# A change to a kernel

A Trainium2 kernel in raw Bass. Each change is traced through the code before it is run; then its result is given, and at the end why.

## The inputs

From the reference program:

~~~python
kernel_name = 'mk_adj_preln_d4_adj_r2_0ea17b'
~~~

The reference program's inputs, by name, type and shape:

~~~text
x: float32 [8, 1024, 128]
adj: float32 [8, 1024, 1024]
nodemask: float32 [8, 1024]
L0_gnn_epsilon: float32 []
L0_gnn_W1: float32 [128, 512]
L0_gnn_b1: float32 [512]
L0_gnn_rms_weight: float32 [512]
L0_gnn_W2: float32 [512, 128]
L0_gnn_b2: float32 [128]
L1_gnn_W_rel: float32 [128, 128]
L1_gnn_b_rel: float32 [128]
L1_gnn_W_root: float32 [128, 128]
L1_gnn_ln_gamma: float32 [128]
L1_gnn_ln_beta: float32 [128]
L2_gnn_weight: float32 [128, 128]
L2_gnn_bias: float32 [128]
L3_gnn_weight: float32 [5, 128, 128]
L3_gnn_w_ih: float32 [384, 128]
L3_gnn_w_hh: float32 [384, 128]
L3_gnn_b_ih: float32 [384]
L3_gnn_b_hh: float32 [384]
~~~

## The kernel

This version passes the check below. Parts that the changes do not touch are left out, as marked.

~~~python
from contextlib import ExitStack
import concourse.bass as bass
from concourse import mybir
ALU = mybir.AluOpType
ACT = mybir.ActivationFunctionType
F32 = mybir.dt.float32
F32R = mybir.dt.float32r
F16 = mybir.dt.float16
BF16 = mybir.dt.bfloat16
F8 = mybir.dt.float8e4
U16 = mybir.dt.uint16
P = 128
EPS_LN = 1e-5
EPS_RMS = 1e-6
HSCALE = 1024.0
AHEAD = {"gru": 0, "front": 1, "next": 2}
HEAD_ADJ = 4
SP_ORDER = [
    "front adj 4, front adj 5, front adj 6, front adj 7, next adj 0, gru mask, gru store 0",
    "gru store 1, next adj 1, next adj 2, next adj 3, next x",
]
PE_ORDER = [
    "gru agg 0 0 0, front adj 4 0, front adj 4 1, gru agg 0 0 1, front adj 5 0, front adj 5 1",
    "gru agg 0 1 0, gru agg 0 1 1, front adj 6 0, front adj 6 1, gru hn 0 0, gru r 0 0",
    "gru z 0 0, gru in 0 0, front adj 7 0, front adj 7 1, gru hn 0 1, gru r 0 1",
    "front turn0 0, gru z 0 1, front turn0 1, front gather 0 0 0, front gather 0 0 1",
    "gru hT 0 0, gru in 0 1, front gather 0 0 2, front gather 0 0 3, front gather 0 1 0",
    "front gather 0 1 1, front gather 0 1 2, front gather 0 1 3, gru agg 1 0 0, gru agg 1 0 1",
    "front mlp1 0, gru hT 0 1, gru hn 1 0, front mlp1 1, gru agg 1 1 0, gru agg 1 1 1",
    "front mlp1 2, gru r 1 0, front mlp1 3, front hidT 0, gru z 1 0, gru in 1 0, gru hn 1 1",
    "front hidT 1, front mlp1 4, gru r 1 1, front mlp1 5, gru z 1 1, front mlp2 0",
    "front hidT 2, gru hT 1 0, gru in 1 1, front hidT 3, front mlp1 6, gru agg 2 0 0",
    "front mlp1 7, gru agg 2 0 1, gru hT 1 1, front mlpT 0, front mlp2 1, front hidT 4",
    "gru agg 2 1 0, front hidT 5, gru agg 2 1 1, front mlpT 1, front mlp2 2, front hidT 6",
    "gru hn 2 0, gru r 2 0, front hidT 7, gru z 2 0, gru in 2 0, front mlpT 2, front mlp2 3",
    "gru hn 2 1, front mlpT 3, gru r 2 1, gru z 2 1, gru hT 2 0, gru in 2 1, gru agg 3 0 0",
    "gru agg 3 0 1, gru hT 2 1, gru hn 3 0, gru agg 3 1 0, gru agg 3 1 1, gru r 3 0",
    "gru z 3 0, gru in 3 0, front turn1 0, front turn1 1, gru hn 3 1, gru r 3 1, gru z 3 1",
    "front gather 1 0 0, front gather 1 0 1, gru hT 3 0, gru in 3 1, front gather 1 0 2",
    "front gather 1 0 3, gru agg 4 0 0, front gather 1 1 0, gru agg 4 0 1, gru hT 3 1",
    "front gather 1 1 1, front gather 1 1 2, gru agg 4 1 0, gru agg 4 1 1, front gather 1 1 3",
    "front conv 1 0, front conv 1 1, front convT 1 0, front convT 1 1, gru hn 4 0, gru r 4 0",
    "gru z 4 0, gru in 4 0, gru hn 4 1, gru r 4 1, gru z 4 1, gru in 4 1, gru hT 4 0",
    "front gather 2 0 0, front gather 2 0 1, front gather 2 0 2, front gather 2 0 3",
    "gru hT 4 1, front gather 2 1 0, front gather 2 1 1, front gather 2 1 2",
    "front gather 2 1 3, front conv 2 0, front conv 2 1, front convT 2 0, front convT 2 1",
    "next adj 0 0, next adj 0 1, next adj 1 0, next adj 1 1, next adj 2 0, next adj 2 1",
    "next adj 3 0, next adj 3 1, front h0T 0, front h0T 1",
]
ACT_ORDER = [
    "front adj 4 0, front adj 4 1, front adj 5 0, front adj 5 1, gru agg 0 0, front adj 6 0",
    "front adj 6 1, gru agg 0 1, gru r 0 0, front input 0, front adj 7 0, front adj 7 1",
    "gru z 0 0, gru 1-z 0 0, gru n 0 0, gru r 0 1, gru hT 0 0, gru z 0 1, gru 1-z 0 1",
    "gru n 0 1, front gather 0 0, front gather 0 1, gru hT 0 1, front square 0",
    "front square 1, gru agg 1 0, front sigmoid 0, front sigmoid 1, gru agg 1 1",
    "front square 2, gru r 1 0, front hidT 0, front square 3, gru z 1 0, gru 1-z 1 0",
    "front hidT 1, front sigmoid 2, gru n 1 0, front square 4, gru r 1 1, front square 5",
    "front sigmoid 3, front hidT 2, gru hT 1 0, front mlp2 0, gru z 1 1, gru 1-z 1 1",
    "front hidT 3, gru n 1 1, front square 6, front sigmoid 4, front square 7, gru hT 1 1",
    "front sigmoid 5, front mlp2 1, front hidT 4, front sigmoid 6, front hidT 5",
    "front sigmoid 7, gru agg 2 0, front hidT 6, gru agg 2 1, front mlp2 2, gru r 2 0",
    "front hidT 7, gru z 2 0, gru 1-z 2 0, gru n 2 0, front mlp2 3, gru r 2 1, gru hT 2 0",
    "gru z 2 1, gru 1-z 2 1, gru n 2 1, gru hT 2 1, front relu1, gru agg 3 0, gru r 3 0",
    "gru agg 3 1, gru z 3 0, front input 1, gru 1-z 3 0, front turn1 0, gru n 3 0",
    "front turn1 1, gru r 3 1, gru hT 3 0, gru z 3 1, gru 1-z 3 1, gru n 3 1, gru hT 3 1",
    "front gather 1 0, gru agg 4 0, front gather 1 1, front conv 1 0, gru agg 4 1",
    "front conv 1 1, gru r 4 0, gru z 4 0, gru 1-z 4 0, gru n 4 0, gru r 4 1, front input 2",
    "gru z 4 1, gru 1-z 4 1, gru n 4 1, front gather 2 0, front gather 2 1, front conv 2 0",
    "front conv 2 1, next adj 0 0, next adj 0 1, next adj 1 0, next adj 1 1, next adj 2 0",
    "next adj 2 1, front h0relu 0, front h0relu 1, next adj 3 0, next adj 3 1, front h0n 0",
    "front h0n 1, front h0T 0, front h0T 1",
]
DVE_ORDER = [
    "front edge 4, front stats 0, front adj 4 0, front adj 4 1, front var 0, front edge 5",
    "front adj 5 0, front adj 5 1, front norm 0, gru agg 0 0, front adj 6 0, front adj 6 1",
    "gru agg 0 1, front edge 6, gru rhn 0 0, front input 0, front adj 7 0, front adj 7 1",
    "gru narg 0 0, front edge 7, front turn0 0, gru zn 0 0, gru h 0 0, gru rhn 0 1",
    "front turn0 1, gru hT 0 0, gru narg 0 1, gru zn 0 1, gru h 0 1, front sum 0",
    "front gather 0 0, front sum 1, front gather 0 1, front mlp1 0, gru hT 0 1, front mlp1 1",
    "front msq 0, front rms 0, gru agg 1 0, front rms 1, front mlp1 2, gru agg 1 1",
    "front mlp1 3, gru rhn 1 0, front hidT 0, front msq 1, gru narg 1 0, front rms 2",
    "front mlp1 4, front hidT 1, front mlp1 5, gru zn 1 0, front rms 3, front msq 2",
    "gru h 1 0, gru rhn 1 1, front hidT 2, gru hT 1 0, gru narg 1 1, front rms 4",
    "front mlp1 6, gru zn 1 1, front hidT 3, gru h 1 1, front mlp1 7, front rms 5",
    "front mlpT 0, front msq 3, gru hT 1 1, front rms 6, front hidT 4, front hidT 5",
    "front rms 7, front mlpT 1, gru agg 2 0, front hidT 6, gru agg 2 1, gru rhn 2 0",
# ... lines 87 to 93 left out
    "gru narg 4 0, front norm 3, gru zn 4 0, gru h 4 0, front input 2, gru rhn 4 1",
    "gru narg 4 1, gru hT 4 0, gru zn 4 1, gru h 4 1, front gather 2 0, gru hT 4 1",
    "front gather 2 1, front convT 2 0, front convT 2 1, next edge 0, front stats 4",
    "next adj 0 0, next adj 0 1, next edge 1, front var 4, next adj 1 0, next adj 1 1",
    "next edge 2, front norm 4, next adj 2 0, next adj 2 1, next edge 3, next adj 3 0",
    "next adj 3 1, front h0n 0, front h0n 1",
]
POOL_ORDER = [
    "front power 0, gru zh 0 0, gru zh 0 1, gru split 1 0, front rms 0, gru split 1 1",
# ... lines 103 to 107 left out
    "front split 0 0, front split 0 1",
]
def adj_preln_kernel(nc, t_in, out):
    x, adj, nodemask = t_in["x"], t_in["adj"], t_in["nodemask"]
    B, N, D = x.shape
    H = t_in["W1"].shape[1]
    L = t_in["WlT"].shape[0]
    KT = N // P
    HB = H // P
    CH = 512
    NC = N // CH
    TC = CH // P
# ... lines 120 to 122 left out
    with ctx:
        def sb(name, shape, dt):
            return ctx.enter_context(nc.sbuf_tensor(name, shape, dt))
        def pb(name):
            return ctx.enter_context(nc.psum_tensor(name, [P, CH], F32))
        per = {}
        def sem(name, per_graph):
            s = ctx.enter_context(nc.semaphore(name))
            per[s.name] = per_graph
            return s
        def nth(signal, g, k):
            value = g * per[signal.name] + k
            return max(value, 0) if isinstance(value, int) else value
        def held(eng, value):
            return value if isinstance(value, int) else eng.to_reg(value)
        adjT_hi = sb("adjT_hi", [P, KT, N], F32R)
        adjT_lo = sb("adjT_lo", [P, KT, N], F32R)
        edges_next = sb("edges_next", [P, KT, N], F8)
        edges = sb("edges", [P, KT, N], F8)
        adj_rows = sb("adj_rows", [P, 2, N], F32)
        xf = sb("xf", [P, KT, D], F32)
        xg = sb("xg", [P, KT, D], F32)
        fn_hi = sb("fn_hi", [P, KT, D], F32R)
        fn_lo = sb("fn_lo", [P, KT, D], F32R)
# ... lines 147 to 163 left out
        NB = H + HB * D + 3 * D + G3
# ... lines 165 to 171 left out
        cols = sb("cols", [P, 16], F32)
        mask = sb("mask", [P, KT], F32)
        stats = sb("stats", [P, KT, 6], F32)
# ... lines 175 to 188 left out
        R_IH, R_L = NB, NB + G3
        O_W1, O_W2, O_REL = 0, H, H + HB * D
        O_ROOT, O_L2 = O_REL + D, O_REL + 2 * D
        O_HH, O_G = O_REL + 3 * D, NB
        def w(o, n=P):
            return w_hi[:, o:o + n], w_lo[:, o:o + n]
        B2, BREL, BL2, BIR, BIZ, BIN, BHR, BHZ, BHN, EPSC, BR, BZ, NEG_BZ = range(13)
        def col(k):
            return cols[:, k:k + 1]
        bank = [pb(f"bank{i}") for i in range(8)]
        P_R, P_Z, P_HN, P_IN = bank[0], bank[1], bank[2], bank[3]
        P_S = bank[4:6]
        P_T = bank[0:2]
        P_F = bank[6:8]
# ... lines 203 to 208 left out
        setup_done = sem("setup_done", 0)
        adj_in = [sem(f"adj_in{i}", 16 * KT // 2) for i in range(2)]
        x_in = sem("x_in", 16)
        mask_in = sem("mask_in", 16)
        out_stored = sem("out_stored", 32)
        adj_turned = sem("adj_turned", 2 * KT)
        adj_hi_done = sem("adj_hi_done", 2 * KT)
        adj_lo_done = sem("adj_lo_done", 2 * KT)
        edges_done = sem("edges_done", KT)
        edges_taken = sem("edges_taken", 1)
        bn_done = sem("bn_done", 5)
# ... lines 220 to 232 left out
        ag_done = sem("ag_done", 6)
# ... lines 234 to 255 left out
        x3_done = sem("x3_done", 2)
# ... lines 257 to 260 left out
        h_new = sem("h_new", 2 * L + 2)
# ... lines 262 to 277 left out
        def run(eng, order, stages, prepare=lambda: None):
            steps = [step.split() for line in order for step in line.split(", ")]
            def go(g, parts):
                for part, name, *k in steps:
                    if part in parts:
                        stages[name](g + AHEAD[part], *map(int, k))
            go(-2, ("next",))
            prepare()
            go(-1, ("front", "next"))
            go(0, ("gru", "front", "next"))
            with eng.Fori(1, B - 2) as g:
                go(g, ("gru", "front", "next"))
            go(B - 2, ("gru", "front"))
            go(B - 1, ("gru",))
        @block.sync
        def _(sp):
            def load_x(f):
                count = held(sp, nth(x3_done, f, 0))
                sp.wait_ge(setup_done, 1)
                sp.wait_ge(x3_done, count)
                sp.dma_start(xf[:, :, :], x[f, :, :].rearrange("(t p) d -> p t d", p=P)
                             ).then_inc(x_in, 16)
            def load_adj(f, t):
                count = held(sp, nth(adj_turned, f, 2 * t - 2))
                sp.wait_ge(setup_done, 1)
                sp.wait_ge(adj_turned, count)
                count = held(sp, nth(edges_done, f, t - 1))
                sp.wait_ge(setup_done, 1)
                sp.wait_ge(edges_done, count)
                sp.dma_start(adj_rows[:, t % 2, :], adj[f, t * P:(t + 1) * P, :]
                             ).then_inc(adj_in[t % 2], 16)
            def load_mask(g):
                count = held(sp, nth(out_done, g, 0))
                sp.wait_ge(setup_done, 1)
                sp.wait_ge(out_done, count)
                sp.dma_start(mask[:, :], nodemask[g, :, :]).then_inc(mask_in, 16)
            def store(g, c):
                count = held(sp, nth(out_done, g, c + 1))
                sp.wait_ge(setup_done, 1)
                sp.wait_ge(out_done, count)
                sp.dma_start(out[g, c * CH:(c + 1) * CH, :].rearrange("(t p) d -> p t d", p=P),
                             xg[:, c * TC:(c + 1) * TC, :]).then_inc(out_stored, 16)
            run(sp, SP_ORDER, {"x": load_x, "adj": load_adj, "mask": load_mask, "store": store})
            sp.wait_ge(out_stored, nth(out_stored, B, 0))
        N_WLOADS = 16 * 18
        @block.tensor
        def _(pe):
            def product(ps, weight, moving, start, stop):
                (wh, wl), (mh, ml) = weight, moving
                pe.matmul(ps, wh, mh, start=start, stop=False)
                pe.matmul(ps, wl, mh, start=False, stop=False)
                return pe.matmul(ps, wh, ml, start=False, stop=stop)
            def turn(ps, tiles):
                for j, tile in enumerate(tiles):
                    last = pe.transpose(ps[:, j * P:(j + 1) * P], tile, ident[:, :])
                return last
            def adj_turn(f, t, q):
                pe.wait_ge(adj_in[t % 2], nth(adj_in[t % 2], f, 16 * (t // 2 + 1)))
                if t == 0:
                    pe.wait_ge(x3_done, nth(x3_done, f, q + 1 - 2))
                if t == HEAD_ADJ:
                    pe.wait_ge(h_new, nth(h_new, f, q + 1 - 12))
                pe.wait_ge(adj_lo_done, nth(adj_lo_done, f, 2 * t + q - 1))
                turn(P_F[q], [adj_rows[:, t % 2, (4 * q + j) * P:(4 * q + j + 1) * P]
                              for j in range(4)]).then_inc(adj_turned, 1)
            def h_turn0(f, c):
                pe.wait_ge(normed, nth(normed, f, 1))
                pe.wait_ge(adj_lo_done, nth(adj_lo_done, f, 2 * (KT - 1) + c + 1))
                turn(P_F[c], [c1[:, c * TC + j, :] for j in range(TC)]).then_inc(fn_turned, 1)
            def gather(f, layer, c, quarter):
                pe.wait_ge(fn_lo_done, nth(fn_lo_done, f, layer + 1))
                if layer == 0:
                    pe.wait_ge(adj_lo_done, nth(adj_lo_done, f, 2 * KT))
                    pe.wait_ge(ehT_done, nth(ehT_done, f, c + 1))
                if layer == 1:
                    pe.wait_ge(hT_lo_done, nth(hT_lo_done, f, c + 1))
                if layer == 2:
                    pe.wait_ge(x2_done, nth(x2_done, f, c + 1))
                cs = slice(c * CH, (c + 1) * CH)
                for m in range(quarter * KT // 4, (quarter + 1) * KT // 4):
                    last = product(P_F[c][:, :], (fn_hi[:, m, :], fn_lo[:, m, :]),
                                   (adjT_hi[:, m, cs], adjT_lo[:, m, cs]),
                                   start=(m == 0), stop=(m == KT - 1))
                if quarter == 3:
                    last.then_inc(ag_done, 1)
            def mlp1(f, t):
                if t == 0:
                    pe.wait_ge(w_lo_done, 1)
# ... lines 366 to 372 left out
            def hid_turn(f, t):
                pe.wait_ge(x1_done, nth(x1_done, f, t // 2 - 1))
                pe.wait_ge(silu_done, nth(silu_done, f, t + 1))
                pe.wait_ge(hidT_lo_done, nth(hidT_lo_done, f, t))
                turn(P_F[1], [hid[:, t % 4, b * P:(b + 1) * P] for b in range(HB)]
                     ).then_inc(hid_turned, 1)
# ... lines 379 to 388 left out
            def mlp_turn(f, v):
                pe.wait_ge(mlp_biased, nth(mlp_biased, f, v + 1))
                pe.wait_ge(hidT_lo_done, nth(hidT_lo_done, f, min(2 * v + 4, KT)))
                pe.wait_ge(x1_done, nth(x1_done, f, v))
                turn(P_F[1], [mlp_outT[:, j * P:(j + 1) * P] for j in range(2)]).then_inc(mlp_turned, 1)
            def h_turn1(f, c):
                pe.wait_ge(affine, nth(affine, f, 1))
                pe.wait_ge(x1_done, nth(x1_done, f, 4))
                turn(P_F[c], [c2[:, c * TC + j, :] for j in range(TC)]).then_inc(fn_turned, 1)
            def conv(f, layer, c):
                cs = slice(c * CH, (c + 1) * CH)
                pe.wait_ge(ag_lo_done, nth(ag_lo_done, f, 2 * layer + 1 + c))
# ... lines 401 to 407 left out
            def conv_turn(f, layer, c):
                pe.wait_ge(conv_biased, nth(conv_biased, f, 2 * layer - 2 + c + 1))
                turn(P_F[c], [conv_outT[:, (c * TC + j) * P:(c * TC + j + 1) * P]
                              for j in range(TC)]).then_inc(conv_turned, 1)
            def h0_turn(f, c):
                pe.wait_ge(hr_done, nth(hr_done, f, c + 1))
                if isinstance(f, int) and f == B - 1:
                    pe.wait_ge(x3_done, nth(x3_done, f, c + 1))
                else:
                    pe.wait_ge(adj_lo_done, nth(adj_lo_done, f + 1, 2 * HEAD_ADJ - 1 + c))
                turn(P_F[c], [c1[:, c * TC + j, :] for j in range(TC)]).then_inc(h0_turned, 1)
            def gru_gather(g, s, half, c):
                if s == 0 and half == 0 and c == 0:
                    count = held(pe, nth(edges_taken, g, 1))
                    pe.wait_ge(setup_done, 1)
                    pe.wait_ge(edges_taken, count)
                count = held(pe, nth(gn_lo_done, g, 2 * s + half + 1))
                pe.wait_ge(setup_done, 1)
                pe.wait_ge(gn_lo_done, count)
                for m in range(half * TC, (half + 1) * TC):
                    for part in (gn_hi, gn_lo):
                        last = pe.matmul(P_S[c][:, :], part[:, m, :],
                                         edges[:, m, c * CH:(c + 1) * CH],
                                         start=(m == 0 and part is gn_hi),
                                         stop=(m == KT - 1 and part is gn_lo))
                if half == 1:
                    last.then_inc(s_done, 1)
            def state(c):
                cs = slice(c * CH, (c + 1) * CH)
                return h_hi[:, cs], h_lo[:, cs]
            def arrived(c):
                cs = slice(c * CH, (c + 1) * CH)
                return s_hi[:, cs], s_lo[:, cs]
            def gate_hn(g, s, c):
                i = 2 * s + c
                pe.wait_ge(h_lo_done, nth(h_lo_done, g, i + 1))
                pe.wait_ge(rhn_done, nth(rhn_done, g, i))
                product(P_HN[:, :], w(O_HH + 2 * D), state(c), True, True).then_inc(gate_done, 1)
# ... lines 446 to 454 left out
            def gate_z(g, s, c):
                i = 2 * s + c
                pe.wait_ge(keep_done, nth(keep_done, g, i))
                product(P_Z[:, :], w(O_HH + D), state(c), True, False)
                product(P_Z[:, :], w(O_G + s * G3 + D), arrived(c), False, True
                        ).then_inc(gate_done, 1)
            def gate_in(g, s, c):
                i = 2 * s + c
                pe.wait_ge(narg_done, nth(narg_done, g, i))
                product(P_IN[:, :], w(O_G + s * G3 + 2 * D), arrived(c), True, True
                        ).then_inc(gate_done, 1)
            def state_turn(g, s, c):
                pe.wait_ge(h_new, nth(h_new, g, 2 + 2 * s + c + 1))
                if c == 0:
                    pe.wait_ge(rz_done, nth(rz_done, g, 4 * s + 3))
                else:
                    pe.wait_ge(keep_done, nth(keep_done, g, 2 * s + 2))
                turn(P_T[c], [h[:, (c * TC + j) * P:(c * TC + j + 1) * P] for j in range(TC)]
                     ).then_inc(h_turned, 1)
            def fold_weights():
                pe.wait_ge(w_loaded, N_WLOADS)
                for l in range(L):
                    pe.matmul(bank[l][:, 0:G3], raw[:, R_L + l * D:R_L + (l + 1) * D],
                              raw[:, R_IH:R_IH + G3], start=True, stop=True).then_inc(fold_done, 1)
            pe.wait_ge(ident_done, 3)
            run(pe, PE_ORDER, {
                "adj": adj_turn, "turn0": h_turn0, "gather": gather, "mlp1": mlp1,
                "hidT": hid_turn, "mlp2": mlp2, "mlpT": mlp_turn, "turn1": h_turn1, "conv": conv,
                "convT": conv_turn, "h0T": h0_turn, "agg": gru_gather, "hn": gate_hn, "r": gate_r,
                "in": gate_in, "z": gate_z, "hT": state_turn}, fold_weights)
        @block.scalar
        def _(act):
            def load_w(dst, src):
                act.dma_start(dst, src).then_inc(w_loaded, 16)
# ... lines 489 to 502 left out
                load_w(col(k), t_in[name].rearrange("(p a) -> p a", a=1))
            load_w(cols[:, BIR:BIR + 3], t_in["b_ih"])
            load_w(cols[:, BHR:BHR + 3], t_in["b_hh"])
            def adj_hi(f, t, q):
                act.wait_ge(adj_turned, nth(adj_turned, f, 2 * t + q + 1))
                act.activation(adjT_hi[:, 4 * q:4 * q + 4, t * P:(t + 1) * P],
                               P_F[q][:, :].rearrange("p (j n) -> p j n", j=4), ACT.Copy
                               ).then_inc(adj_hi_done, 1)
            def input_hi(f, layer):
                if layer == 1:
                    act.wait_ge(affine, nth(affine, f, 1))
                    act.activation(fn_hi[:, :, :], c2, ACT.Copy).then_inc(fn_hi_done, 1)
                else:
                    act.wait_ge(normed, nth(normed, f, 1 if layer == 0 else 4))
                    act.activation(fn_hi[:, :, :], c1, ACT.Relu).then_inc(fn_hi_done, 1)
            def agg_hi(f, layer, c):
                cs = slice(c * CH, (c + 1) * CH)
                if layer == 0:
                    act.wait_ge(ag_summed, nth(ag_summed, f, c + 1))
                    act.activation(ag_hi[:, cs], ehT[:, cs], ACT.Copy).then_inc(ag_hi_done, 1)
                else:
                    act.wait_ge(ag_done, nth(ag_done, f, 2 * layer + c + 1))
                    act.activation(ag_hi[:, cs], P_F[c][:, :], ACT.Copy).then_inc(ag_hi_done, 1)
            def square(f, t):
                act.wait_ge(hid_biased, nth(hid_biased, f, t + 1))
                act.wait_ge(squared, nth(squared, f, t))
                act.activation(junk[:, :], hid[:, t % 4, :], ACT.Square,
                               accum_out=ssq[:, t:t + 1]).then_inc(squared, 1)
            def sigmoid(f, t):
                act.wait_ge(hid_normed, nth(hid_normed, f, t + 1))
                act.wait_ge(silu_done, nth(silu_done, f, t - 1))
                act.activation(sig[:, t % 2, :], hid[:, t % 4, :], ACT.Sigmoid).then_inc(sig_done, 1)
            def hidT_hi(f, t):
                act.wait_ge(hid_turned, nth(hid_turned, f, t + 1))
                act.activation(
                    y_hi[:, :].rearrange("p (b n) -> p b n", b=HB)[:, :, (t % 2) * P:(t % 2 + 1) * P],
                    P_F[1][:, :].rearrange("p (b n) -> p b n", b=HB), ACT.Copy
                ).then_inc(hidT_hi_done, 1)
            def mlp_bias(f, v):
                act.wait_ge(mlp_done, nth(mlp_done, f, v + 1))
                act.wait_ge(mlp_turned, nth(mlp_turned, f, v))
                act.activation(mlp_outT[:, :], P_F[0][:, 0:2 * P], ACT.Identity, bias=col(B2)
                               ).then_inc(mlp_biased, 1)
            def relu1(f):
                act.wait_ge(normed, nth(normed, f, 2))
                act.activation(c1, c1, ACT.Relu).then_inc(relud, 1)
            def hT_hi(f, c):
                cs = slice(c * CH, (c + 1) * CH)
                act.wait_ge(fn_turned, nth(fn_turned, f, 2 + c + 1))
                act.activation(y_hi[:, cs], P_F[c][:, :], ACT.Copy).then_inc(hT_hi_done, 1)
# ... lines 553 to 559 left out
            def h0_relu(f, c):
                part = c1[:, c * TC:(c + 1) * TC, :]
                act.wait_ge(normed, nth(normed, f, 5))
                act.activation(part, part, ACT.Relu, scale=HSCALE).then_inc(hr_done, 1)
            def h0_nodes_hi(f, c):
                ts = slice(c * TC, (c + 1) * TC)
                act.wait_ge(hr_done, nth(hr_done, f, c + 1))
                act.wait_ge(s_done, nth(s_done, f, 0))
                act.activation(gn_hi[:, ts, :], c1[:, ts, :], ACT.Copy).then_inc(gn_hi_done, 1)
            def h0(f, c):
                cs = slice(c * CH, (c + 1) * CH)
                act.wait_ge(h0_turned, nth(h0_turned, f, c + 1))
                act.wait_ge(h_turned, nth(h_turned, f, 0))
                act.activation(h[:, cs], P_F[c][:, :], ACT.Copy, scale=1.0 / HSCALE
                               ).then_inc(h_new, 1)
            def arrived_hi(g, s, c):
                act.wait_ge(s_done, nth(s_done, g, 2 * s + c + 1))
                act.activation(s_hi[:, c * CH:(c + 1) * CH], P_S[c][:, :], ACT.Copy,
                               scale=1.0 / HSCALE).then_inc(s_hi_done, 1)
            def sig_r(g, s, c):
                act.wait_ge(gate_done, nth(gate_done, g, 4 * (2 * s + c) + 2))
                act.activation(r_t[:, c, :], P_R[:, :], ACT.Sigmoid, bias=col(BR)).then_inc(rz_done, 1)
            def sig_z(g, s, c):
                act.wait_ge(gate_done, nth(gate_done, g, 4 * (2 * s + c) + 3))
                act.activation(z_t[:, c, :], P_Z[:, :], ACT.Sigmoid, bias=col(BZ)).then_inc(rz_done, 1)
            def one_minus_z(g, s, c):
                i = 2 * s + c
                act.wait_ge(gate_done, nth(gate_done, g, 4 * i + 3))
                act.wait_ge(rhn_done, nth(rhn_done, g, i + 1))
                act.activation(r_t[:, c, :], P_Z[:, :], ACT.Sigmoid, bias=col(NEG_BZ), scale=-1.0
                               ).then_inc(keep_done, 1)
            def tanh_n(g, s, c):
                act.wait_ge(narg_done, nth(narg_done, g, 2 * s + c + 1))
                act.activation(n_t[:, c, :], n_t[:, c, :], ACT.Tanh, bias=col(BIN)).then_inc(n_done, 1)
            def nodes_hi(g, s, c):
                act.wait_ge(h_turned, nth(h_turned, g, 2 * s + c + 1))
                act.activation(gn_hi[:, c * TC:(c + 1) * TC, :],
                               P_T[c][:, :].rearrange("p (t d) -> p t d", d=D), ACT.Copy,
                               scale=HSCALE).then_inc(gn_hi_done, 1)
# ... lines 599 to 612 left out
        def _(dve):
            def norm_in(j):
                return (xf, xf, c1, xf, xg)[j]
# ... lines 616 to 659 left out
            def input_lo(f, layer):
# ... lines 661 to 665 left out
                else:
                    dve.wait_ge(normed, nth(normed, f, 1 if layer == 0 else 4))
                    dve.scalar_tensor_tensor(fn_lo[:, :, :], c1, 0.0, fn_hi[:, :, :].bitcast(F32),
                                             ALU.max, ALU.subtract).then_inc(fn_lo_done, 1)
            def edge(f, t):
                count = held(dve, nth(adj_in[t % 2], f, 16 * (t // 2 + 1)))
                dve.wait_ge(setup_done, 1)
                dve.wait_ge(adj_in[t % 2], count)
                count = held(dve, nth(edges_taken, f, 0))
                dve.wait_ge(setup_done, 1)
                dve.wait_ge(edges_taken, count)
                dve.tensor_scalar(edges_next[:, t, :], adj_rows[:, t % 2, :], 0.0, None, ALU.not_equal,
                                  saturate=False).then_inc(edges_done, 1)
            def adj_lo(f, t, q):
                js, ns = slice(4 * q, 4 * q + 4), slice(t * P, (t + 1) * P)
                dve.wait_ge(adj_hi_done, nth(adj_hi_done, f, 2 * t + q + 1))
                dve.tensor_tensor(adjT_lo[:, js, ns],
                                  P_F[q][:, :].rearrange("p (j n) -> p j n", j=4),
                                  adjT_hi[:, js, ns].bitcast(F32), ALU.subtract
                                  ).then_inc(adj_lo_done, 1)
            def eps_h(f, c):
                dve.wait_ge(fn_turned, nth(fn_turned, f, c + 1))
                dve.tensor_scalar(ehT[:, c * CH:(c + 1) * CH], P_F[c][:, :], 0.0, col(EPSC),
                                  ALU.max, ALU.mult).then_inc(ehT_done, 1)
            def agg_sum(f, c):
                cs = slice(c * CH, (c + 1) * CH)
                dve.wait_ge(ag_done, nth(ag_done, f, c + 1))
                dve.tensor_tensor(ehT[:, cs], P_F[c][:, :], ehT[:, cs], ALU.add
                                  ).then_inc(ag_summed, 1)
            def agg_lo(f, layer, c):
                cs = slice(c * CH, (c + 1) * CH)
                src = ehT[:, cs] if layer == 0 else P_F[c][:, :]
                dve.wait_ge(ag_hi_done, nth(ag_hi_done, f, 2 * layer + c + 1))
                dve.tensor_tensor(ag_lo[:, cs], src, ag_hi[:, cs].bitcast(F32), ALU.subtract
                                  ).then_inc(ag_lo_done, 1)
            def mlp1_bias(f, t):
                dve.wait_ge(hid_done, nth(hid_done, f, t + 1))
                dve.wait_ge(hid_turned, nth(hid_turned, f, t - 3))
                dve.tensor_tensor(hid[:, t % 4, :], P_F[0][:, :], b1_b[:, :], ALU.add
                                  ).then_inc(hid_biased, 1)
            def mean_square(f, v):
                dve.wait_ge(squared, nth(squared, f, 2 * v + 2))
                dve.tensor_scalar(mseps[:, 2 * v:2 * v + 2], ssq[:, 2 * v:2 * v + 2], 1.0 / H,
                                  EPS_RMS, ALU.mult, ALU.add).then_inc(mseps_done, 1)
            def rms_norm(f, t):
                dve.wait_ge(rrms_done, nth(rrms_done, f, t // 2 + 1))
                dve.scalar_tensor_tensor(hid[:, t % 4, :], hid[:, t % 4, :], rrms[:, t:t + 1],
                                         rms_b[:, :], ALU.mult, ALU.mult).then_inc(hid_normed, 1)
# ... lines 714 to 721 left out
            def x1(f, v):
                part = xf[:, 2 * v:2 * v + 2, :]
                dve.wait_ge(mlp_turned, nth(mlp_turned, f, v + 1))
                dve.tensor_tensor(part, P_F[1][:, 0:2 * P].rearrange("p (t d) -> p t d", d=D),
                                  part, ALU.add).then_inc(x1_done, 1)
            def hT_lo(f, c):
                cs = slice(c * CH, (c + 1) * CH)
                dve.wait_ge(hT_hi_done, nth(hT_hi_done, f, c + 1))
                dve.tensor_tensor(y_lo[:, cs], P_F[c][:, :], y_hi[:, cs].bitcast(F32), ALU.subtract
                                  ).then_inc(hT_lo_done, 1)
# ... lines 732 to 743 left out
            def take_edges(f):
                dve.wait_ge(s_done, nth(s_done, f, 0))
                dve.wait_ge(edges_done, nth(edges_done, f, KT))
                dve.tensor_copy(edges[:, :, :].bitcast(U16), edges_next[:, :, :].bitcast(U16)
                                ).then_inc(edges_taken, 1)
            def h0_nodes_lo(f, c):
                ts = slice(c * TC, (c + 1) * TC)
                dve.wait_ge(gn_hi_done, nth(gn_hi_done, f, c + 1))
                dve.tensor_tensor(gn_lo[:, ts, :], c1[:, ts, :], gn_hi[:, ts, :], ALU.subtract
                                  ).then_inc(gn_lo_done, 1)
# ... lines 754 to 765 left out
            def n_arg(g, s, c):
                i = 2 * s + c
                dve.wait_ge(gate_done, nth(gate_done, g, 4 * i + 4))
                dve.wait_ge(rhn_done, nth(rhn_done, g, i + 1))
                dve.tensor_tensor(n_t[:, c, :], P_IN[:, :], n_t[:, c, :], ALU.add).then_inc(narg_done, 1)
# ... lines 771 to 832 left out
            def add_skip(f):
                pool.wait_ge(relud, nth(relud, f, 1))
                pool.tensor_tensor(xf[:, :, :], xf[:, :, :], c1, ALU.add).then_inc(skip_added, 1)
            def rms_power(f, v):
                pool.wait_ge(mseps_done, nth(mseps_done, f, v + 1))
                pool.tensor_tensor(rrms[:, 2 * v:2 * v + 2], mseps[:, 2 * v:2 * v + 2],
                                   neghalf[:, 0:2], ALU.pow).then_inc(rrms_done, 1)
            def silu(f, t):
                pool.wait_ge(sig_done, nth(sig_done, f, t + 1))
                pool.tensor_tensor(hid[:, t % 4, :], hid[:, t % 4, :], sig[:, t % 2, :],
                                   ALU.mult).then_inc(silu_done, 1)
            def old_part(g, s, c):
                cs = slice(c * CH, (c + 1) * CH)
                pool.wait_ge(rz_done, nth(rz_done, g, 2 * (2 * s + c) + 2))
                pool.tensor_tensor(z_t[:, c, :], z_t[:, c, :], h[:, cs], ALU.mult
                                   ).then_inc(old_part_done, 1)
# ... lines 849 to 865 left out
def kernel(**inputs):
# ... lines 867 to 869 left out
    from concourse.bass_utils import run_bass_kernel_spmd as _run
    c = _np.ascontiguousarray
    laid = {
        "x": c(inputs["x"]), "adj": c(inputs["adj"]), "nodemask": c(_np.transpose(inputs["nodemask"].reshape(8, 8, 128), (0, 2, 1))),
        "epsilon": c(inputs["L0_gnn_epsilon"]).reshape(1),
        "W1": c(inputs["L0_gnn_W1"]), "b1": c(inputs["L0_gnn_b1"]), "rms": c(inputs["L0_gnn_rms_weight"]),
        "W2": c(inputs["L0_gnn_W2"]), "b2": c(inputs["L0_gnn_b2"]),
# ... lines 877 to 882 left out
        "b_ih": c(_np.transpose(inputs["L3_gnn_b_ih"].reshape(3, 128))),
        "b_hh": c(_np.transpose(inputs["L3_gnn_b_hh"].reshape(3, 128))),
    }
    nc = _bacc.Bacc("TRN2", target_bir_lowering=False, num_devices=1)
    arrays, args = {}, {}
    for name, a in laid.items():
        arrays[f"in_{name}_dram"] = a
        args[name] = nc.dram_tensor(f"in_{name}_dram", a.shape, _mybir.dt.from_np(a.dtype),
                                    kind="ExternalInput").ap()
    out = nc.dram_tensor("out_0_dram", laid["x"].shape, _mybir.dt.from_np(laid["x"].dtype),
# ... lines 893 to 897 left out
~~~

## The check

Each version is built for the chip and then run in the instruction-level simulator with its race detector on. The run must end, and the outputs must be finite and agree with the reference within bounds. A version can fail by a data race, a semaphore race, a deadlock, NaN or inf, wrong values, a read of memory that it has not written, or a refusal by the build. The simulator fills memory that was never written with NaN and refuses most reads of bytes that still belong to an earlier tile.

## Change 1, to the kernel above

~~~diff
--- before.py
+++ after.py
@@ -15,49 +15,48 @@
 HSCALE = 1024.0
 AHEAD = {"gru": 0, "front": 1, "next": 2}
 HEAD_ADJ = 4
+COLS = 3
 SP_ORDER = [
-    "front adj 4, front adj 5, front adj 6, front adj 7, next adj 0, gru mask, gru store 0",
-    "gru store 1, next adj 1, next adj 2, next adj 3, next x",
+    "front cols 4, front adj 4, front cols 5, front adj 5, front cols 6, front adj 6",
+    "front cols 7, front adj 7, next cols 0, next adj 0, gru mask, gru store 0, gru store 1",
+    "next cols 1, next adj 1, next cols 2, next adj 2, next cols 3, next adj 3, next x",
 ]
 PE_ORDER = [
-    "gru agg 0 0 0, front adj 4 0, front adj 4 1, gru agg 0 0 1, front adj 5 0, front adj 5 1",
-    "gru agg 0 1 0, gru agg 0 1 1, front adj 6 0, front adj 6 1, gru hn 0 0, gru r 0 0",
-    "gru z 0 0, gru in 0 0, front adj 7 0, front adj 7 1, gru hn 0 1, gru r 0 1",
-    "front turn0 0, gru z 0 1, front turn0 1, front gather 0 0 0, front gather 0 0 1",
-    "gru hT 0 0, gru in 0 1, front gather 0 0 2, front gather 0 0 3, front gather 0 1 0",
-    "front gather 0 1 1, front gather 0 1 2, front gather 0 1 3, gru agg 1 0 0, gru agg 1 0 1",
-    "front mlp1 0, gru hT 0 1, gru hn 1 0, front mlp1 1, gru agg 1 1 0, gru agg 1 1 1",
-    "front mlp1 2, gru r 1 0, front mlp1 3, front hidT 0, gru z 1 0, gru in 1 0, gru hn 1 1",
-    "front hidT 1, front mlp1 4, gru r 1 1, front mlp1 5, gru z 1 1, front mlp2 0",
-    "front hidT 2, gru hT 1 0, gru in 1 1, front hidT 3, front mlp1 6, gru agg 2 0 0",
-    "front mlp1 7, gru agg 2 0 1, gru hT 1 1, front mlpT 0, front mlp2 1, front hidT 4",
-    "gru agg 2 1 0, front hidT 5, gru agg 2 1 1, front mlpT 1, front mlp2 2, front hidT 6",
-    "gru hn 2 0, gru r 2 0, front hidT 7, gru z 2 0, gru in 2 0, front mlpT 2, front mlp2 3",
-    "gru hn 2 1, front mlpT 3, gru r 2 1, gru z 2 1, gru hT 2 0, gru in 2 1, gru agg 3 0 0",
-    "gru agg 3 0 1, gru hT 2 1, gru hn 3 0, gru agg 3 1 0, gru agg 3 1 1, gru r 3 0",
-    "gru z 3 0, gru in 3 0, front turn1 0, front turn1 1, gru hn 3 1, gru r 3 1, gru z 3 1",
-    "front gather 1 0 0, front gather 1 0 1, gru hT 3 0, gru in 3 1, front gather 1 0 2",
-    "front gather 1 0 3, gru agg 4 0 0, front gather 1 1 0, gru agg 4 0 1, gru hT 3 1",
-    "front gather 1 1 1, front gather 1 1 2, gru agg 4 1 0, gru agg 4 1 1, front gather 1 1 3",
-    "front conv 1 0, front conv 1 1, front convT 1 0, front convT 1 1, gru hn 4 0, gru r 4 0",
-    "gru z 4 0, gru in 4 0, gru hn 4 1, gru r 4 1, gru z 4 1, gru in 4 1, gru hT 4 0",
-    "front gather 2 0 0, front gather 2 0 1, front gather 2 0 2, front gather 2 0 3",
-    "gru hT 4 1, front gather 2 1 0, front gather 2 1 1, front gather 2 1 2",
-    "front gather 2 1 3, front conv 2 0, front conv 2 1, front convT 2 0, front convT 2 1",
-    "next adj 0 0, next adj 0 1, next adj 1 0, next adj 1 1, next adj 2 0, next adj 2 1",
-    "next adj 3 0, next adj 3 1, front h0T 0, front h0T 1",
+    "gru agg 0 0 0, gru agg 0 0 1, gru agg 0 1 0, gru agg 0 1 1, gru hn 0 0, gru r 0 0",
+    "gru z 0 0, gru in 0 0, gru hn 0 1, gru r 0 1, front turn0 0, gru z 0 1, front turn0 1",
+    "front gather 0 0 0, front gather 0 0 1, gru hT 0 0, gru in 0 1, front gather 0 0 2",
+    "front gather 0 0 3, front gather 0 1 0, front gather 0 1 1, front gather 0 1 2",
+    "front gather 0 1 3, gru agg 1 0 0, gru agg 1 0 1, front mlp1 0, gru hT 0 1, gru hn 1 0",
+    "front mlp1 1, gru agg 1 1 0, gru agg 1 1 1, front mlp1 2, gru r 1 0, front mlp1 3",
+    "front hidT 0, gru z 1 0, gru in 1 0, gru hn 1 1, front hidT 1, front mlp1 4, gru r 1 1",
+    "front mlp1 5, gru z 1 1, front mlp2 0, front hidT 2, gru hT 1 0, gru in 1 1",
+    "front hidT 3, front mlp1 6, gru agg 2 0 0, front mlp1 7, gru agg 2 0 1, gru hT 1 1",
+    "front mlpT 0, front mlp2 1, front hidT 4, gru agg 2 1 0, front hidT 5, gru agg 2 1 1",
+    "front mlpT 1, front mlp2 2, front hidT 6, gru hn 2 0, gru r 2 0, front hidT 7, gru z 2 0",
+    "gru in 2 0, front mlpT 2, front mlp2 3, gru hn 2 1, front mlpT 3, gru r 2 1, gru z 2 1",
+    "gru hT 2 0, gru in 2 1, gru agg 3 0 0, gru agg 3 0 1, gru hT 2 1, gru hn 3 0",
+    "gru agg 3 1 0, gru agg 3 1 1, gru r 3 0, gru z 3 0, gru in 3 0, front turn1 0",
+    "front turn1 1, gru hn 3 1, gru r 3 1, gru z 3 1, front gather 1 0 0, front gather 1 0 1",
+    "gru hT 3 0, gru in 3 1, front gather 1 0 2, front gather 1 0 3, gru agg 4 0 0",
+    "front gather 1 1 0, gru agg 4 0 1, gru hT 3 1, front gather 1 1 1, front gather 1 1 2",
+    "gru agg 4 1 0, gru agg 4 1 1, front gather 1 1 3, front conv 1 0, front conv 1 1",
+    "front convT 1 0, front convT 1 1, gru hn 4 0, gru r 4 0, gru z 4 0, gru in 4 0",
+    "gru hn 4 1, gru r 4 1, gru z 4 1, gru in 4 1, gru hT 4 0, front gather 2 0 0",
+    "front gather 2 0 1, front gather 2 0 2, front gather 2 0 3, gru hT 4 1",
+    "front gather 2 1 0, front gather 2 1 1, front gather 2 1 2, front gather 2 1 3",
+    "front conv 2 0, front conv 2 1, front convT 2 0, front convT 2 1, front h0T 0",
+    "front h0T 1",
 ]
 ACT_ORDER = [
-    "front adj 4 0, front adj 4 1, front adj 5 0, front adj 5 1, gru agg 0 0, front adj 6 0",
-    "front adj 6 1, gru agg 0 1, gru r 0 0, front input 0, front adj 7 0, front adj 7 1",
-    "gru z 0 0, gru 1-z 0 0, gru n 0 0, gru r 0 1, gru hT 0 0, gru z 0 1, gru 1-z 0 1",
-    "gru n 0 1, front gather 0 0, front gather 0 1, gru hT 0 1, front square 0",
-    "front square 1, gru agg 1 0, front sigmoid 0, front sigmoid 1, gru agg 1 1",
-    "front square 2, gru r 1 0, front hidT 0, front square 3, gru z 1 0, gru 1-z 1 0",
-    "front hidT 1, front sigmoid 2, gru n 1 0, front square 4, gru r 1 1, front square 5",
-    "front sigmoid 3, front hidT 2, gru hT 1 0, front mlp2 0, gru z 1 1, gru 1-z 1 1",
-    "front hidT 3, gru n 1 1, front square 6, front sigmoid 4, front square 7, gru hT 1 1",
-    "front sigmoid 5, front mlp2 1, front hidT 4, front sigmoid 6, front hidT 5",
+    "front adj 4, front adj 5, gru agg 0 0, front adj 6, gru agg 0 1, gru r 0 0",
+    "front input 0, front adj 7, gru z 0 0, gru 1-z 0 0, gru n 0 0, gru r 0 1, gru hT 0 0",
+    "gru z 0 1, gru 1-z 0 1, gru n 0 1, front gather 0 0, front gather 0 1, gru hT 0 1",
+    "front square 0, front square 1, gru agg 1 0, front sigmoid 0, front sigmoid 1",
+    "gru agg 1 1, front square 2, gru r 1 0, front hidT 0, front square 3, gru z 1 0",
+    "gru 1-z 1 0, front hidT 1, front sigmoid 2, gru n 1 0, front square 4, gru r 1 1",
+    "front square 5, front sigmoid 3, front hidT 2, gru hT 1 0, front mlp2 0, gru z 1 1",
+    "gru 1-z 1 1, front hidT 3, gru n 1 1, front square 6, front sigmoid 4, front square 7",
+    "gru hT 1 1, front sigmoid 5, front mlp2 1, front hidT 4, front sigmoid 6, front hidT 5",
     "front sigmoid 7, gru agg 2 0, front hidT 6, gru agg 2 1, front mlp2 2, gru r 2 0",
     "front hidT 7, gru z 2 0, gru 1-z 2 0, gru n 2 0, front mlp2 3, gru r 2 1, gru hT 2 0",
     "gru z 2 1, gru 1-z 2 1, gru n 2 1, gru hT 2 1, front relu1, gru agg 3 0, gru r 3 0",
@@ -66,21 +65,19 @@
     "front gather 1 0, gru agg 4 0, front gather 1 1, front conv 1 0, gru agg 4 1",
     "front conv 1 1, gru r 4 0, gru z 4 0, gru 1-z 4 0, gru n 4 0, gru r 4 1, front input 2",
     "gru z 4 1, gru 1-z 4 1, gru n 4 1, front gather 2 0, front gather 2 1, front conv 2 0",
-    "front conv 2 1, next adj 0 0, next adj 0 1, next adj 1 0, next adj 1 1, next adj 2 0",
-    "next adj 2 1, front h0relu 0, front h0relu 1, next adj 3 0, next adj 3 1, front h0n 0",
-    "front h0n 1, front h0T 0, front h0T 1",
+    "front conv 2 1, next adj 0, next adj 1, next adj 2, front h0relu 0, front h0relu 1",
+    "next adj 3, front h0n 0, front h0n 1, front h0T 0, front h0T 1",
 ]
 DVE_ORDER = [
-    "front edge 4, front stats 0, front adj 4 0, front adj 4 1, front var 0, front edge 5",
-    "front adj 5 0, front adj 5 1, front norm 0, gru agg 0 0, front adj 6 0, front adj 6 1",
-    "gru agg 0 1, front edge 6, gru rhn 0 0, front input 0, front adj 7 0, front adj 7 1",
-    "gru narg 0 0, front edge 7, front turn0 0, gru zn 0 0, gru h 0 0, gru rhn 0 1",
-    "front turn0 1, gru hT 0 0, gru narg 0 1, gru zn 0 1, gru h 0 1, front sum 0",
-    "front gather 0 0, front sum 1, front gather 0 1, front mlp1 0, gru hT 0 1, front mlp1 1",
-    "front msq 0, front rms 0, gru agg 1 0, front rms 1, front mlp1 2, gru agg 1 1",
-    "front mlp1 3, gru rhn 1 0, front hidT 0, front msq 1, gru narg 1 0, front rms 2",
-    "front mlp1 4, front hidT 1, front mlp1 5, gru zn 1 0, front rms 3, front msq 2",
-    "gru h 1 0, gru rhn 1 1, front hidT 2, gru hT 1 0, gru narg 1 1, front rms 4",
+    "front edge 4, front stats 0, front adj 4, front var 0, front edge 5, front adj 5",
+    "front norm 0, gru agg 0 0, front adj 6, gru agg 0 1, front edge 6, gru rhn 0 0",
+    "front input 0, front adj 7, gru narg 0 0, front edge 7, front turn0 0, gru zn 0 0",
+    "gru h 0 0, gru rhn 0 1, front turn0 1, gru hT 0 0, gru narg 0 1, gru zn 0 1, gru h 0 1",
+    "front sum 0, front gather 0 0, front sum 1, front gather 0 1, front mlp1 0, gru hT 0 1",
+    "front mlp1 1, front msq 0, front rms 0, gru agg 1 0, front rms 1, front mlp1 2",
+    "gru agg 1 1, front mlp1 3, gru rhn 1 0, front hidT 0, front msq 1, gru narg 1 0",
+    "front rms 2, front mlp1 4, front hidT 1, front mlp1 5, gru zn 1 0, front rms 3",
+    "front msq 2, gru h 1 0, gru rhn 1 1, front hidT 2, gru hT 1 0, gru narg 1 1, front rms 4",
     "front mlp1 6, gru zn 1 1, front hidT 3, gru h 1 1, front mlp1 7, front rms 5",
     "front mlpT 0, front msq 3, gru hT 1 1, front rms 6, front hidT 4, front hidT 5",
     "front rms 7, front mlpT 1, gru agg 2 0, front hidT 6, gru agg 2 1, gru rhn 2 0",
@@ -94,9 +91,8 @@
     "gru narg 4 0, front norm 3, gru zn 4 0, gru h 4 0, front input 2, gru rhn 4 1",
     "gru narg 4 1, gru hT 4 0, gru zn 4 1, gru h 4 1, front gather 2 0, gru hT 4 1",
     "front gather 2 1, front convT 2 0, front convT 2 1, next edge 0, front stats 4",
-    "next adj 0 0, next adj 0 1, next edge 1, front var 4, next adj 1 0, next adj 1 1",
-    "next edge 2, front norm 4, next adj 2 0, next adj 2 1, next edge 3, next adj 3 0",
-    "next adj 3 1, front h0n 0, front h0n 1",
+    "next adj 0, next edge 1, front var 4, next adj 1, next edge 2, front norm 4, next adj 2",
+    "next edge 3, next adj 3, front h0n 0, front h0n 1",
 ]
 POOL_ORDER = [
     "front power 0, gru zh 0 0, gru zh 0 1, gru split 1 0, front rms 0, gru split 1 1",
@@ -108,7 +104,7 @@
     "front split 0 0, front split 0 1",
 ]
 def adj_preln_kernel(nc, t_in, out):
-    x, adj, nodemask = t_in["x"], t_in["adj"], t_in["nodemask"]
+    x, adj, adjT, nodemask = t_in["x"], t_in["adj"], t_in["adjT"], t_in["nodemask"]
     B, N, D = x.shape
     H = t_in["W1"].shape[1]
     L = t_in["WlT"].shape[0]
@@ -140,6 +136,7 @@
         edges_next = sb("edges_next", [P, KT, N], F8)
         edges = sb("edges", [P, KT, N], F8)
         adj_rows = sb("adj_rows", [P, 2, N], F32)
+        adj_cols = sb("adj_cols", [P, COLS, N], F32)
         xf = sb("xf", [P, KT, D], F32)
         xg = sb("xg", [P, KT, D], F32)
         fn_hi = sb("fn_hi", [P, KT, D], F32R)
@@ -211,9 +208,9 @@
         x_in = sem("x_in", 16)
         mask_in = sem("mask_in", 16)
         out_stored = sem("out_stored", 32)
-        adj_turned = sem("adj_turned", 2 * KT)
-        adj_hi_done = sem("adj_hi_done", 2 * KT)
-        adj_lo_done = sem("adj_lo_done", 2 * KT)
+        cols_in = sem("cols_in", 16 * KT)
+        adj_hi_done = sem("adj_hi_done", KT)
+        adj_lo_done = sem("adj_lo_done", KT)
         edges_done = sem("edges_done", KT)
         edges_taken = sem("edges_taken", 1)
         bn_done = sem("bn_done", 5)
@@ -298,14 +295,17 @@
                 sp.dma_start(xf[:, :, :], x[f, :, :].rearrange("(t p) d -> p t d", p=P)
                              ).then_inc(x_in, 16)
             def load_adj(f, t):
-                count = held(sp, nth(adj_turned, f, 2 * t - 2))
-                sp.wait_ge(setup_done, 1)
-                sp.wait_ge(adj_turned, count)
                 count = held(sp, nth(edges_done, f, t - 1))
                 sp.wait_ge(setup_done, 1)
                 sp.wait_ge(edges_done, count)
                 sp.dma_start(adj_rows[:, t % 2, :], adj[f, t * P:(t + 1) * P, :]
                              ).then_inc(adj_in[t % 2], 16)
+            def load_cols(f, m):
+                count = held(sp, nth(adj_lo_done, f, m - COLS + 1))
+                sp.wait_ge(setup_done, 1)
+                sp.wait_ge(adj_lo_done, count)
+                sp.dma_start(adj_cols[:, m % COLS, :], adjT[f, m * P:(m + 1) * P, :]
+                             ).then_inc(cols_in, 16)
             def load_mask(g):
                 count = held(sp, nth(out_done, g, 0))
                 sp.wait_ge(setup_done, 1)
@@ -317,7 +317,7 @@
                 sp.wait_ge(out_done, count)
                 sp.dma_start(out[g, c * CH:(c + 1) * CH, :].rearrange("(t p) d -> p t d", p=P),
                              xg[:, c * TC:(c + 1) * TC, :]).then_inc(out_stored, 16)
-            run(sp, SP_ORDER, {"x": load_x, "adj": load_adj, "mask": load_mask, "store": store})
+            run(sp, SP_ORDER, {"x": load_x, "adj": load_adj, "cols": load_cols, "mask": load_mask, "store": store})
             sp.wait_ge(out_stored, nth(out_stored, B, 0))
         N_WLOADS = 16 * 18
         @block.tensor
@@ -331,23 +331,15 @@
                 for j, tile in enumerate(tiles):
                     last = pe.transpose(ps[:, j * P:(j + 1) * P], tile, ident[:, :])
                 return last
-            def adj_turn(f, t, q):
-                pe.wait_ge(adj_in[t % 2], nth(adj_in[t % 2], f, 16 * (t // 2 + 1)))
-                if t == 0:
-                    pe.wait_ge(x3_done, nth(x3_done, f, q + 1 - 2))
-                if t == HEAD_ADJ:
-                    pe.wait_ge(h_new, nth(h_new, f, q + 1 - 12))
-                pe.wait_ge(adj_lo_done, nth(adj_lo_done, f, 2 * t + q - 1))
-                turn(P_F[q], [adj_rows[:, t % 2, (4 * q + j) * P:(4 * q + j + 1) * P]
-                              for j in range(4)]).then_inc(adj_turned, 1)
             def h_turn0(f, c):
                 pe.wait_ge(normed, nth(normed, f, 1))
-                pe.wait_ge(adj_lo_done, nth(adj_lo_done, f, 2 * (KT - 1) + c + 1))
+                pe.wait_ge(x3_done, nth(x3_done, f, 0))
+                pe.wait_ge(h_new, nth(h_new, f, c + 1 - 12))
                 turn(P_F[c], [c1[:, c * TC + j, :] for j in range(TC)]).then_inc(fn_turned, 1)
             def gather(f, layer, c, quarter):
                 pe.wait_ge(fn_lo_done, nth(fn_lo_done, f, layer + 1))
                 if layer == 0:
-                    pe.wait_ge(adj_lo_done, nth(adj_lo_done, f, 2 * KT))
+                    pe.wait_ge(adj_lo_done, nth(adj_lo_done, f, 2 * quarter + 2))
                     pe.wait_ge(ehT_done, nth(ehT_done, f, c + 1))
                 if layer == 1:
                     pe.wait_ge(hT_lo_done, nth(hT_lo_done, f, c + 1))
@@ -411,10 +403,7 @@
                               for j in range(TC)]).then_inc(conv_turned, 1)
             def h0_turn(f, c):
                 pe.wait_ge(hr_done, nth(hr_done, f, c + 1))
-                if isinstance(f, int) and f == B - 1:
-                    pe.wait_ge(x3_done, nth(x3_done, f, c + 1))
-                else:
-                    pe.wait_ge(adj_lo_done, nth(adj_lo_done, f + 1, 2 * HEAD_ADJ - 1 + c))
+                pe.wait_ge(x3_done, nth(x3_done, f, c + 1))
                 turn(P_F[c], [c1[:, c * TC + j, :] for j in range(TC)]).then_inc(h0_turned, 1)
             def gru_gather(g, s, half, c):
                 if s == 0 and half == 0 and c == 0:
@@ -478,7 +467,7 @@
                               raw[:, R_IH:R_IH + G3], start=True, stop=True).then_inc(fold_done, 1)
             pe.wait_ge(ident_done, 3)
             run(pe, PE_ORDER, {
-                "adj": adj_turn, "turn0": h_turn0, "gather": gather, "mlp1": mlp1,
+                "turn0": h_turn0, "gather": gather, "mlp1": mlp1,
                 "hidT": hid_turn, "mlp2": mlp2, "mlpT": mlp_turn, "turn1": h_turn1, "conv": conv,
                 "convT": conv_turn, "h0T": h0_turn, "agg": gru_gather, "hn": gate_hn, "r": gate_r,
                 "in": gate_in, "z": gate_z, "hT": state_turn}, fold_weights)
@@ -503,10 +492,10 @@
                 load_w(col(k), t_in[name].rearrange("(p a) -> p a", a=1))
             load_w(cols[:, BIR:BIR + 3], t_in["b_ih"])
             load_w(cols[:, BHR:BHR + 3], t_in["b_hh"])
-            def adj_hi(f, t, q):
-                act.wait_ge(adj_turned, nth(adj_turned, f, 2 * t + q + 1))
-                act.activation(adjT_hi[:, 4 * q:4 * q + 4, t * P:(t + 1) * P],
-                               P_F[q][:, :].rearrange("p (j n) -> p j n", j=4), ACT.Copy
+            def adj_hi(f, m):
+                act.wait_ge(cols_in, nth(cols_in, f, 16 * (m + 1)))
+                act.wait_ge(ag_done, nth(ag_done, f, 0))
+                act.activation(adjT_hi[:, m, :], adj_cols[:, m % COLS, :], ACT.Copy
                                ).then_inc(adj_hi_done, 1)
             def input_hi(f, layer):
                 if layer == 1:
@@ -676,12 +665,10 @@
                 dve.wait_ge(edges_taken, count)
                 dve.tensor_scalar(edges_next[:, t, :], adj_rows[:, t % 2, :], 0.0, None, ALU.not_equal,
                                   saturate=False).then_inc(edges_done, 1)
-            def adj_lo(f, t, q):
-                js, ns = slice(4 * q, 4 * q + 4), slice(t * P, (t + 1) * P)
-                dve.wait_ge(adj_hi_done, nth(adj_hi_done, f, 2 * t + q + 1))
-                dve.tensor_tensor(adjT_lo[:, js, ns],
-                                  P_F[q][:, :].rearrange("p (j n) -> p j n", j=4),
-                                  adjT_hi[:, js, ns].bitcast(F32), ALU.subtract
+            def adj_lo(f, m):
+                dve.wait_ge(adj_hi_done, nth(adj_hi_done, f, m + 1))
+                dve.tensor_tensor(adjT_lo[:, m, :], adj_cols[:, m % COLS, :],
+                                  adjT_hi[:, m, :].bitcast(F32), ALU.subtract
                                   ).then_inc(adj_lo_done, 1)
             def eps_h(f, c):
                 dve.wait_ge(fn_turned, nth(fn_turned, f, c + 1))
@@ -870,7 +857,7 @@
     from concourse.bass_utils import run_bass_kernel_spmd as _run
     c = _np.ascontiguousarray
     laid = {
-        "x": c(inputs["x"]), "adj": c(inputs["adj"]), "nodemask": c(_np.transpose(inputs["nodemask"].reshape(8, 8, 128), (0, 2, 1))),
+        "x": c(inputs["x"]), "adj": c(inputs["adj"]), "adjT": c(_np.transpose(inputs["adj"], (0, 2, 1))), "nodemask": c(_np.transpose(inputs["nodemask"].reshape(8, 8, 128), (0, 2, 1))),
         "epsilon": c(inputs["L0_gnn_epsilon"]).reshape(1),
         "W1": c(inputs["L0_gnn_W1"]), "b1": c(inputs["L0_gnn_b1"]), "rms": c(inputs["L0_gnn_rms_weight"]),
         "W2": c(inputs["L0_gnn_W2"]), "b2": c(inputs["L0_gnn_b2"]),
@@ -883,7 +870,7 @@
         "b_ih": c(_np.transpose(inputs["L3_gnn_b_ih"].reshape(3, 128))),
         "b_hh": c(_np.transpose(inputs["L3_gnn_b_hh"].reshape(3, 128))),
     }
-    nc = _bacc.Bacc("TRN2", target_bir_lowering=False, num_devices=1)
+    nc = _bacc.Bacc("TRN2", target_bir_lowering=False, num_devices=1, dynamic_dma_scratch_size=1024)
     arrays, args = {}, {}
     for name, a in laid.items():
         arrays[f"in_{name}_dram"] = a
~~~

### Trace

**Step 1, the hunks in order.**
- `COLS = 3` is new, and `SP_ORDER` gains `cols m` before each `adj m`.
- `PE_ORDER` loses every `adj` step. In `ACT_ORDER` and `DVE_ORDER`, `adj t q` becomes `adj m`.
- The kernel takes a new DRAM input `adjT`.
- The new SBUF tensor `adj_cols` is [128, 3, N] fp32, three slots of N*4 bytes.
- The semaphore `adj_turned` goes. `cols_in` (16*KT per graph) comes. `adj_hi_done` and `adj_lo_done` drop to KT per graph.
- `load_adj` loses its `adj_turned` wait. `load_cols` is new.
- `adj_turn` is removed. `h_turn0` gains waits on `x3_done` and `h_new`. The layer 0 `gather` waits for `2 * quarter + 2`. `h0_turn` waits only on `x3_done`.
- `adj_hi` and `adj_lo` read `adj_cols` in place of `P_F`.
- The host passes a transposed `adj`, and `dynamic_dma_scratch_size=1024` is set.

**Step 2, sizes and space.** `nodemask` is reshaped to (8, 8, 128), so N = 1024, KT = 8, CH = 512, NC = 2. `adj_cols` adds 3*1024*4 = 12,288 bytes per partition. The SWDGE scratch is set to 1024, while several other tensors are on left-out lines. The total cannot be formed, so nothing is concluded about space.

**Step 3, layout and operands.** Slice m of `adjT` puts rows m*128..m*128+127 of the transpose on the partitions, and `adjT_hi[:, m, :]` takes all 1024 columns. The old path wrote `adjT_hi[:, 4q+j, t*P:(t+1)*P]` from the transpose of block (t, 4q+j). Both give the same value at [p, m, n], namely adj[n, m*128+p]. ACT copies fp32 SBUF to F32R and DVE subtracts two SBUF inputs, each on all 128 partitions starting at quadrant 0. The operands are legal and the values agree.

**Step 4, `adj_rows` without `adj_turned`.** Its only reader is now `edge`. `load_adj(f, t)` waits for `edges_done` >= 8f + t - 1, so edge t-2 has finished with slot t%2. For t = 0 the count 8f-1 covers edge 6 of the previous graph, the last user of slot 0. For t = 1, 8f covers edge 7. Two divides 8, so the slots remain protected.

**Step 5, reuse of `adjT_hi/lo` and the gathers.** `adj_hi` waits for `nth(ag_done, f, 0)` = 6f, meaning all six gathers of the previous graph have ended. `adj_lo` follows through `adj_hi_done`. `gather(f, 0, c, quarter)` reads m = 2*quarter and 2*quarter+1 and waits for 8f + 2*quarter + 2: quarter 0 needs slices 0 and 1, quarter 3 needs all eight. These counts match.

**Step 6, the `P_F` banks.** `h_turn0` overwrites `P_F[c]`, last written by `h0_turn(f-1, c)` and read by ACT `h0`, which increments `h_new`. Five agg steps give L = 5, hence 12 per graph. `nth(h_new, f, c+1-12)` = 12(f-1)+c+1, exactly that `h0`. `h0_turn` waits for `x3_done` at c+1. The body of `conv_add` is left out, but the name and the old wait on the `x3_done` of the same bank point to the reader of the conv transposes. No printed line contradicts it.

**Step 7, the completion count of `cols_in`.** Which loads may be in flight together? `load_cols(f, m)` waits only for `setup_done` and `adj_lo_done` >= 8f + m - 2, clipped to 0.
- Prologue, `go(-2, ("next",))`, f = 0. SP issues cols 0 (count 0) and adj 0 (0), cols 1 (0) and adj 1 (0), then cols 2 (0). Only adj 2 then waits, for `edges_done` 1.
- So three DMAs that each add 16 to the one `cols_in` are outstanding before any reader has run.
- ACT `adj_hi(0, 0)` does `act.wait_ge(cols_in, 16)`.

Does the sharing of one SP queue close this? The Trainium skill's DMA page says a DMA's 16 is the sum of increments from engines that finish independently, and that completion is not FIFO per issuing engine. With two DMAs in flight on one semaphore a wait for the first can be filled by early increments of the second, and the page's advice is one semaphore per in-flight slot. Nothing between cols 0 and cols 1 waits for cols 0. The value 16 can therefore be met by increments from loads 0, 1 and 2, with slot 0 still partly unwritten. By contrast `adj_in` has two semaphores, and each load on one of them waits for the edge step that consumed the previous load. This wait is not tied to its own increments.

Middle trip: m = 5 is issued after slice 2 is finished, with 3 and 4 possibly in flight, and `adj_hi` for slice 3 waits for 64. The same ambiguity holds on every graph.

**Step 8, slot reuse across graphs.** Slot is m % 3 and 8 % 3 = 2, so the slots do not line up between graphs.
- Graph f-1: slice 5 in slot 2, slice 6 in slot 0, slice 7 in slot 1.
- Graph f, m = 0 goes to slot 0. Its wait is 8f - 2, so only slices 0..5 of f-1 are finished. Slice 6 needs 8f - 1.
- m = 1 goes to slot 1 and waits for 8f - 1, while slice 7 needs 8f.
- m = 2 waits for 8f and is safe.

Does another wait ahead of `next cols 0` cover it? SP does `front adj 7` just before, waiting for edges 0..5. In `DVE_ORDER` edge 5 precedes adj 5, so neither this nor anything earlier on SP waits for slice 6. `next adj 0` stands after `next cols 0`. The DMA for f = 1, slice 0, can write slot 0 while ACT and DVE still read slice 6 of graph 0. That is an unordered write against reads, first met in `go(-1, ...)` and again each trip. For m = 1 the prologue has it too, since edge 6 does not imply adj 7.

**Step 9, hangs.** cols 4..7 wait for `adj_lo` 2..5. DVE and ACT list adj 0..3 in the previous part's `next` and 4..7 at the front. PE no longer feeds them. No cycle appears among the printed lines.

**Step 10, weighing.** Two faults stand. The shared `cols_in` is met at the very first slice of graph 0, where three uncompleted DMAs can satisfy one wait. The slot overwrite with 3 against 8 comes one pass later, as a data race on `adj_cols`. A detector that treats same-queue completions as ordered would reach the data race instead, but the DMA ordering statement speaks against that. The expected first report is a semaphore race on `cols_in`, with the `adj_cols` race as the next candidate.

Verdict before the run: it fails with a semaphore race (chance of passing: 4 in 100).

### Result

The version failed with a semaphore race.

~~~text
SemaphoreRace: Activation (I-4417) waits for semaphore $112 cols_in >= 16, which can be met by SP (I-54) (incremented it to 16) and also by SP (I-66) (incremented it to 48): on hardware the wait may pass after either.
~~~

## Trying a fix

Step 7 found this: ACT waits for `$112 cols_in >= 16`, while SP I-54 brings it to 16 and I-66 to 48. A repair needs one semaphore per slot and, for slices 0 and 1, waits for slices 6 and 7 of the previous graph.

~~~diff
--- before.py
+++ after.py
@@ -209,5 +209,5 @@
         mask_in = sem("mask_in", 16)
         out_stored = sem("out_stored", 32)
-        cols_in = sem("cols_in", 16 * KT)
+        cols_in = [sem(f"cols_in{i}", 16 * len(range(i, KT, COLS))) for i in range(COLS)]
         adj_hi_done = sem("adj_hi_done", KT)
         adj_lo_done = sem("adj_lo_done", KT)
@@ -302,9 +302,9 @@
                              ).then_inc(adj_in[t % 2], 16)
             def load_cols(f, m):
-                count = held(sp, nth(adj_lo_done, f, m - COLS + 1))
+                count = held(sp, nth(adj_lo_done, f, max(m - COLS + 1, min(m - 1, 0))))
                 sp.wait_ge(setup_done, 1)
                 sp.wait_ge(adj_lo_done, count)
                 sp.dma_start(adj_cols[:, m % COLS, :], adjT[f, m * P:(m + 1) * P, :]
-                             ).then_inc(cols_in, 16)
+                             ).then_inc(cols_in[m % COLS], 16)
             def load_mask(g):
                 count = held(sp, nth(out_done, g, 0))
@@ -494,5 +494,5 @@
             load_w(cols[:, BHR:BHR + 3], t_in["b_hh"])
             def adj_hi(f, m):
-                act.wait_ge(cols_in, nth(cols_in, f, 16 * (m + 1)))
+                act.wait_ge(cols_in[m % COLS], nth(cols_in[m % COLS], f, 16 * (m // COLS + 1)))
                 act.wait_ge(ag_done, nth(ag_done, f, 0))
                 act.activation(adjT_hi[:, m, :], adj_cols[:, m % COLS, :], ACT.Copy
~~~

Per graph the three semaphores gain 48, 48 and 32. Each load now follows the `adj_lo` of its slot's last user, so one load per semaphore is open. Slices 0, 1 and 2 wait for 8f-1, 8f and 8f; later ones keep m-2. Those waits name steps of the preceding pass, so no cycle is expected. Two more semaphores are needed. The remaining risk is an ordering that the removed `adj_turn` gave to left-out lines. Chance of passing: 87 in 100.

The patched version passed the check.

The run confirms the per-slot semaphores and the longer reuse waits together; neither hunk was tested alone, and the patched version was not run on a chip. The patch cures the fault and keeps all three slots. Loads 0 and 1 of a graph now wait for one slice more each. The forecast's "steps of the preceding pass" is false: `front adj 6` and `front adj 7` stand in the same `go` as `next cols 0` and `next cols 1`.

## Why change 1 failed

The rule is in the Trainium skill's DMA page: when several DMAs in flight add to one semaphore, a wait for the count of the earlier ones alone is not safe, because a later one's engine completions can fill that count. Waiting for the total of all of them is safe. Before the change, loads alternated between the two `adj_in` semaphores, and each waited for `adj_turned` and `edges_done`, so the slot's previous load had been consumed.

A chip could be harmed: the same page reports stale partitions observed on trn2 from exactly this sharing.

The trace in hindsight. Step 7 decided it, and its count of three loads outstanding before any reader has run holds. Step 1 says that `h0_turn` waits only on `x3_done`; it still waits for `hr_done` as well.

Recounted, step 8's second fault holds in the code. No run reported it: the first message names the semaphore alone, and the patch mended both before the next run. Step 6 rested partly on `conv_add`, of which neither the name nor the body is printed, and step 2 formed no space total. The patched version, with `adj_cols` of the same size, passes with both as they are.

To carry over. When a change adds a ring of DMA-filled slots, ask of each wait which loads that it does not count can be in flight on the same semaphore. Where there are any, and nothing ahead of their issue waits for the loads that it counts, give each slot its own semaphore, or wait for the total of all the loads in flight. Check also that the reuse wait names the slot's true last reader, above all where the ring size does not divide the loads per graph.
